# A change to a kernel

A Trainium2 kernel in raw Bass. Each change is traced through the code before it is run; then its result is given, and at the end why.

## The inputs

From the reference program:

~~~python
kernel_name = 'mk_conv_seq_d4_conv_nchw1024_r4_b827c9'
~~~

The reference program's inputs, by name, type and shape:

~~~text
x: float32 [1, 256, 32, 32]
L0_conv_mask: float32 [1, 4, 8, 8]
L0_conv_w1: float32 [64, 64, 1, 1]
L0_conv_w2: float32 [64, 16, 3, 3]
L0_conv_w3: float32 [256, 16, 1, 1]
L1_conv_w1: float32 [64, 256, 1, 1]
L1_conv_gn1_scale: float32 [64]
L1_conv_gn1_bias: float32 [64]
L1_conv_w_off: float32 [27, 64, 3, 3]
L1_conv_b_off: float32 [27]
L1_conv_w2: float32 [64, 64, 3, 3]
L1_conv_gn2_scale: float32 [64]
L1_conv_gn2_bias: float32 [64]
L1_conv_w3: float32 [256, 64, 1, 1]
L1_conv_gn3_scale: float32 [256]
L1_conv_gn3_bias: float32 [256]
L2_conv_w1: float32 [64, 256, 1, 1]
L2_conv_b1: float32 [64]
L2_conv_w_off: float32 [18, 64, 3, 3]
L2_conv_b_off: float32 [18]
L2_conv_w2: float32 [64, 64, 3, 3]
L2_conv_b2: float32 [64]
L2_conv_w3: float32 [256, 64, 1, 1]
L2_conv_b3: float32 [256]
L3_conv_theta_w: float32 [16, 256]
L3_conv_theta_b: float32 [16]
L3_conv_phi_w: float32 [16, 256]
L3_conv_phi_b: float32 [16]
L3_conv_g_w: float32 [16, 256]
L3_conv_g_b: float32 [16]
L3_conv_w_w: float32 [256, 16]
L3_conv_w_b: float32 [256]
L3_conv_bn_gamma: float32 [256]
L3_conv_bn_beta: float32 [256]
~~~

## The kernel

This version passes the check below. Parts that the changes do not touch are left out, as marked.

~~~python
from contextlib import ExitStack
import concourse.bass as bass
from concourse import mybir
F32 = mybir.dt.float32
F32R = mybir.dt.float32r
I32 = mybir.dt.int32
ALU = mybir.AluOpType
ACT = mybir.ActivationFunctionType
P = 128
C = 256
CT = C // P
H = W = 32
N = H * W
HALF = N // 2
TILES = N // P
ROWS = P // W
HID = 64
TAPS = 9
DENSE = 3
GTAPS = TAPS - DENSE
PAIRS = GTAPS // 2
CHUNKS = DENSE * TILES
PARTS = [(0, 4), (4, GTAPS)]
# ... lines 24 to 34 left out
CORNERS = 4
PATCH = CORNERS * HID
PW = W + 2
GROUPS0 = 4
G0 = HID // GROUPS0
D = 16
# ... lines 41 to 53 stand in the diff
B_C1 = 0
B_FT = [1, 0]
B_TPG = [1, 0]
B_OM = 2
B_ST = [2, 3]
B_SMALL = 3
B_OFF = 4
B_V = 0
B_V2 = 7
B_D = [4, 5]
B_Y = 6
# ... lines 65 to 67 left out
def conv_chain(nc, x_in, first_in, second_in, wb_in, out):
    with ExitStack() as ctx:
        def sb(name, shape, dt=F32):
            return ctx.enter_context(nc.sbuf_tensor(name, shape, dt))
        def sem(name):
            return ctx.enter_context(nc.semaphore(name))
# ... lines 74 to 80 left out
        fld = {}
# ... lines 82 to 86 left out
        ident = fld["ident"]
        mask_x = sb("mask_x", [HID, 8, W])
        mask = sb("mask", [P, N])
        w1bd = sb("w1bd", [P, CT, GROUPS0, G0])
        w2s = sb("w2s", [P, TAPS, 2, HID], F32R)
# ... lines 92 to 121 stand in the diff
        near_x = sb("near_x", [P, N])
        w2bd = (near_x[:, 0:TAPS * HID]
                .rearrange("p (t g o) -> p t g o", t=TAPS, g=GROUPS0))
        hat_x = sb("hat_x", [P, DENSE, N])
        mod_x = m0
        near_y = sb("near_y", [P, HRING, N])
        S_own = sb("S", [P, N])
        S = [S_own[:], x0[:, 0, :], x0[:, 1, :], mask[:]]
# ... lines 130 to 137 left out
        zeros = sb("zeros", [P, P])
# ... lines 139 to 145 left out
        ps = ctx.enter_context(nc.psum_tensor("ps", [P, 8, 512], F32))
# ... lines 147 to 154 left out
        s_low = sem("s_low")
        s_d = sem("s_d")
        s_c1 = [sem(f"s_c1_{b}") for b in range(3)]
# ... lines 158 to 164 stand in the diff
        s_c2 = [sem(f"s_c2_{b}") for b in range(3)]
        s_hid = [sem(f"s_hid{b}") for b in range(3)]
        s_c3 = [sem(f"s_c3_{b}") for b in range(3)]
# ... lines 168 to 173 left out
        s_pow = sem("s_pow")
        s_sb = sem("s_sb")
        s_tr = sem("s_tr")
# ... lines 177 to 183 stand in the diff
        s_gw = sem("s_gw")
        s_ga = sem("s_ga")
# ... lines 186 to 192 stand in the diff
        s_free = [sem(f"s_free{n}") for n in range(len(B_D))]
        s_y = sem("s_y")
        s_nx = sem("s_nx")
        s_hx = sem("s_hx")
        s_hxm = sem("s_hxm")
        s_ny = sem("s_ny")
# ... lines 199 to 210 left out
        def half(ap, h):
            return ap[:, h * HALF:(h + 1) * HALF]
# ... lines 213 to 216 left out
        def as_rows(ap):
            return ap.rearrange("p (y x) -> p y x", x=W)
        def quarter(m, h):
            return ps[:, B_C3 + 2 * m + h, :]
        def chunks_at(u):
            return range(sum(BESIDE[:u]), sum(BESIDE[:u + 1]))
# ... lines 223 to 228 stand in the diff
        order = [(b, i, axis, h) for b in range(2) for i in range(DENSE)
                 for axis in range(0, 3 - b, 2) for h in range(2)]
        def turn(*which):
            return order.index(which) % len(B_D), order.index(which) // len(B_D)
        def table_rows(tab, part):
            rows = tab.rearrange("r s e -> (r s) e").rearrange("(t p) e -> p t e", p=P)
# ... lines 235 to 254 left out
        def _(pool):
            pool.memset(zeros[:], 0.0).then_inc(s_zero, 1)
            pool.memset(split[:].bitcast(F32), 0.0).then_inc(s_const, 1)
            for b in range(2):
                pool.memset(offw[b][:].bitcast(F32), 0.0).then_inc(s_const, 1)
            pool.memset(feat[:, N:], 0.0).then_inc(s_const, 1)
# ... lines 261 to 266 left out
            def gathers(b):
                pool.wait_ge(s_tab[b], 32)
                for t in range(TILES):
                    done = b * TILES + t
                    if t % (TILES // 2) == 0:
                        pool.wait_ge(s_idx, 2 * b + t // (TILES // 2) + 1)
# ... lines 273 to 279 stand in the diff
                        ).then_inc(s_gather[b][t][int(k >= PARTS[1][0])], 16)
            power(1, P, 1)
# ... lines 282 to 287 left out
        def _(dve):
            steps = [0]
            bias_steps = [0]
            def then(ins):
                steps[0] += 1
                ins.then_inc(s_d, 1)
                dve.wait_ge(s_d, steps[0])
            def channel_stats(p, m, parts):
                for i in range(m):
                    then(dve.bn_aggr(mv[0:p, i, :], st[0:p, i, 0:parts, :].rearrange("p a b -> p (a b)")))
                for i in range(m):
                    ins = dve.scalar_tensor_tensor(out=mv[0:p, i, 1:2], in0=mv[0:p, i, 0:1],
                                                   scalar=mv[0:p, i, 0:1], in1=mv[0:p, i, 1:2],
                                                   op0=ALU.mult, op1=ALU.add)
                    ins.then_inc(s_mv, 1) if i == m - 1 else then(ins)
            def scale_bias(norm, p, m, mean, gamma, beta):
# ... lines 304 to 306 left out
                for i in range(m):
                    dve.scalar_tensor_tensor(out=nb[0:p, i:i + 1], in0=nb[0:p, i:i + 1],
                                             scalar=sc[0:p, i:i + 1], in1=beta[:, i:i + 1],
                                             op0=ALU.mult, op1=ALU.add).then_inc(s_sb, 1)
                bias_steps[0] += m
                dve.wait_ge(s_sb, bias_steps[0])
            def group_norm(norm, p, m, gamma, beta):
# ... lines 314 to 320 left out
                dve.tensor_scalar(var[0:p, 0:m], var[0:p, 0:m], -1.0, EPS, ALU.mult,
                                  ALU.add).then_inc(s_var, 1)
# ... lines 323 to 326 left out
            dve.tensor_tensor(w1bd[:], w1c[:, :, None, :].to_broadcast([P, CT, GROUPS0, G0]),
                              w1m[:, :, :, None].to_broadcast([P, CT, GROUPS0, G0]),
                              ALU.mult).then_inc(s_wbd, 1)
# ... lines 330 to 339 left out
            dve.tensor_tensor(w2s[:, :, 1], w2, w2s[:, :, 0].bitcast(F32),
                              ALU.subtract).then_inc(s_wbd, 1)
            dve.tensor_tensor(w3bd[:], fld["w3c"][:, None, :].to_broadcast([P, GROUPS0, HID]),
                              fld["w3m"][:, :, None].to_broadcast([P, GROUPS0, HID]),
                              ALU.mult).then_inc(s_wbd, 1)
            dve.wait_ge(s_const, 6)
            for h in range(2):
# ... lines 347 to 349 left out
                dve.scalar_tensor_tensor(out=half(m0[0:HID], h), in0=half(m0[0:HID], h), scalar=0.0,
                                         in1=half(mask[0:HID], h), op0=ALU.max,
                                         op1=ALU.mult).then_inc(s_masked, 1)
            dve.wait_ge(s_masked, 2)
            for h in range(2):
                dve.wait_ge(s_hi[0], h + 1)
                dve.tensor_tensor(split[HID:P, half_rows(h), 1:1 + W], as_rows(half(m0[0:HID], h)),
# ... lines 357 to 380 stand in the diff
                dve.wait_ge(s_low, h + 1)
                then(dve.tensor_tensor(half(m0[0:HID], h), ps[0:HID, B_OM + h, :],
                                       half(m0[0:HID], h), ALU.add))
                dve.scalar_tensor_tensor(out=hid[0][side(h)], in0=half(m0[0:HID], h), scalar=0.0,
                                         in1=half(mask[0:HID], h), op0=ALU.max,
                                         op1=ALU.mult).then_inc(s_hid[0], 1)
# ... lines 387 to 392 left out
            def split_image(b):
                for h in range(2):
                    rows = slice(1 + h * H // 2, 1 + (h + 1) * H // 2)
# ... lines 396 to 400 left out
                    dve.tensor_tensor(split[HID:P, rows, 1:1 + W], src, hi.bitcast(F32),
                                      ALU.subtract).then_inc(s_lo[b], 1)
            def weigh(b):
                dve.wait_ge(s_V, 3 * b + 3)
                dve.tensor_scalar(V2[:].rearrange("p t e -> p (t e)"), ps[:, B_V2, :], -1.0, None,
                                  ALU.mult).then_inc(s_weigh, 1)
                dve.tensor_reduce(VS[:, 2], ps[:, B_V2, :].rearrange("p (t e) -> p e t", e=HID),
                                  mybir.AxisListType.X, ALU.add).then_inc(s_weigh, 1)
                dve.tensor_scalar(V[:].rearrange("p t d e -> p (t d e)"),
                                  ps[:, B_V:B_V + 2, :].rearrange("p h n -> p (h n)"), -1.0, None,
                                  ALU.mult).then_inc(s_weigh, 1)
                dve.tensor_reduce(VS[:, 0:2].rearrange("p d e -> p (d e)"),
# ... lines 413 to 468 stand in the diff
                dve.wait_ge(s_hx, i + 1)
                for h in range(2):
                    n, count = turn(0, i, 2, h)
                    dve.wait_ge(s_free[n], count + 1)
                dve.tensor_tensor(hat_x[:, i], hat_x[:, i], mod_x[:], ALU.mult).then_inc(s_hxm, 1)
                dve.wait_ge(s_hxm, i + 1)
            def taps_and_corners(b):
                def product(c):
                    cd = b * CHUNKS + c
                    if c % TILES == 0:
                        if b == 0:
                            modulate(c // TILES)
                        else:
                            dve.wait_ge(s_hx, DENSE + c // TILES + 1)
                    dve.wait_ge(s_ny, cd + 1)
                    if cd >= SRING:
                        dve.wait_ge(s_dense, cd - SRING + 1)
                    dve.scalar_tensor_tensor(out=S[cd % SRING], in0=near_y[:, cd % HRING], scalar=1.0,
                                             in1=hat_x[:, c // TILES], op0=ALU.min,
                                             op1=ALU.mult).then_inc(s_S, 1)
                for u in range(UNITS):
                    chunks = list(chunks_at(u + 1))
# ... lines 491 to 497 stand in the diff
                    dve.tensor_tensor(
                        GW[:, :, k0:k1].rearrange("p c k e -> p k c e"),
                        G[:, (b * TILES + t) % RING, k0:k1].rearrange("p k (c e) -> p k c e", e=HID),
                        w.rearrange("p (k c) -> p k c", c=CORNERS)[:, :, :, None]
                        .to_broadcast([P, k1 - k0, CORNERS, HID]), ALU.mult).then_inc(s_gw, 1)
# ... lines 503 to 505 left out
                    dve.tensor_tensor(GA[:, :, k0:k1], GW[:, 0:2, k0:k1], GW[:, 2:4, k0:k1],
                                      ALU.add).then_inc(s_ga, 1)
# ... lines 508 to 512 left out
                    dve.tensor_tensor(GS[:, t % 2, k0:k1], GA[:, 0, k0:k1], GA[:, 1, k0:k1],
                                      ALU.add).then_inc(s_gs, 1)
# ... lines 515 to 530 left out
            for h, m in QUARTERS:
                dve.scalar_tensor_tensor(out=half(x2[:, m, :], h), in0=quarter(m, h),
                                         scalar=sc[:, m:m + 1], in1=half(x1[:, m, :], h),
                                         op0=ALU.mult, op1=ALU.add).then_inc(s_t[1], 1)
# ... lines 535 to 537 left out
            for q, (h, m) in enumerate(LAST_QUARTERS):
                if m:
                    dve.wait_ge(s_c3[2], q + 1)
                    dve.tensor_scalar(half(x3[:, m, :], h), quarter(m, h), fld["b2b3"][:, m:m + 1], 0.0,
                                      ALU.add, ALU.max).then_inc(s_xd[2], 1)
            for h in range(2):
                dve.wait_ge(s_pgm, h + 1)
                tiles = slice(h * TILES // 2, (h + 1) * TILES // 2)
# ... lines 546 to 552 left out
            dve.tensor_copy(at_w[0:D, :], ps[0:D, B_SMALL, 0:C]).then_inc(s_at, 1)
# ... lines 554 to 558 left out
            dve.tensor_scalar(var[:], mv[:, :, 1], EPS, None, ALU.add).then_inc(s_var, 1)
            scale_bias(4, P, CT, mv[:, :, 0], fld["bns"], fld["bnb"])
            for h in range(2):
                dve.scalar_tensor_tensor(out=half(yo[:, 1, :], h), in0=quarter(1, h),
                                         scalar=sc[:, 1:2], in1=half(x3[:, 1, :], h),
                                         op0=ALU.mult, op1=ALU.add).then_inc(s_finD, 1)
                dve.wait_ge(s_finA, h + 1)
                dve.tensor_tensor(half(yo[:, 0, :], h), half(yo[:, 0, :], h), half(x3[:, 0, :], h),
                                  ALU.add).then_inc(s_yo[0], 1)
        @block.scalar
        def _(act):
# ... lines 570 to 577 left out
            for h in range(2):
                act.wait_ge(s_c2[0], h + 1)
                act.activation(half(m0[0:HID], h), ps[HID:P, B_OM + h, :], ACT.Copy).then_inc(s_low, 1)
# ... lines 581 to 584 left out
            def features(b, scale, bias):
                act.wait_ge(s_c1[b], 1)
                for h in range(2):
                    act.activation(half(feat, h), ps[side(h), B_C1, :], ACT.Relu,
                                   scale=1.0 if scale is None else scale[side(h), 0:1],
                                   bias=bias[side(h), 0:1]).then_inc(s_pad[b], 1)
            def sampling(b):
# ... lines 592 to 594 left out
                for h in range(2):
                    act.wait_ge(s_omc, 2 * b + h + 1)
                    act.activation(half(om_sb, h), ps[0:2 * SLOT, B_OFF + h, :],
                                   ACT.Copy).then_inc(s_omA, 1)
                for h in range(2):
# ... lines 600 to 611 stand in the diff
                done = b * DENSE + i
                if b:
                    act.wait_ge(s_S, (i + 1) * TILES)
                if done:
                    act.wait_ge(s_hx, done)
                for h in range(2):
# ... lines 618 to 624 stand in the diff
                act.activation(hat_x[:, i], near_x[:], ACT.Relu, scale=-1.0, bias=1.0).then_inc(s_hx, 1)
            def prepare_modulation(b, i):
                if i:
                    act.wait_ge(s_hxm, i)
# ... lines 629 to 636 stand in the diff
                        prepare_x(b, i)
                    if axis == 2:
                        prepare_modulation(b, i)
            def chunk(b, c):
                cd = b * CHUNKS + c
                if c % TILES == 0:
                    act.wait_ge(s_y, 2 * (b * DENSE + c // TILES + 1))
# ... lines 644 to 650 stand in the diff
                               bias=fld["b2b2"][side(h)]).then_inc(s_hid[2], 1)
            def result(h):
                act.wait_ge(s_c3[2], LAST_QUARTERS.index((h, 0)) + 1)
                act.activation(half(x3[:, 0, :], h), quarter(0, h), ACT.Relu,
                               bias=fld["b2b3"][:, 0:1]).then_inc(s_xa[2], 1)
            def phi_g(h):
# ... lines 657 to 663 stand in the diff
                        chunk(b, c)
                    if u == UNITS - 1 and b:
                        hidden(0)
                    t, part = divmod(u, len(PARTS))
                    act.wait_ge(s_st, b * UNITS + u + 1)
                    q = PART_PAIRS[part]
# ... lines 670 to 677 left out
            act.activation(hid[1][:], ps[:, B_C1, :], ACT.Relu,
                           scale=sc[:, 0:1], bias=nb[:, 0:1]).then_inc(s_hid[1], 2)
            for q, (h, m) in enumerate(QUARTERS):
                act.wait_ge(s_t[1], q + 1)
                act.activation(half(x2[:, m, :], h), half(x2[:, m, :], h), ACT.Relu,
                               bias=nb[:, m:m + 1]).then_inc(s_xd[1] if h else s_xa[1], 1)
# ... lines 684 to 691 left out
            for h in range(2):
                act.activation(half(th[0:D], h), ps[0:D, B_TPG[h], :], ACT.Identity,
                               bias=fld["thb"][0:D]).then_inc(s_th, 1)
            act.wait_ge(s_sb, 1 + 1 + CT + CT)
            for h in range(2):
                act.activation(half(yo[:, 0, :], h), quarter(0, h), ACT.Identity,
                               scale=sc[:, 0:1], bias=nb[:, 0:1]).then_inc(s_finA, 1)
                act.wait_ge(s_finD, h + 1)
                act.activation(half(yo[:, 1, :], h), half(yo[:, 1, :], h), ACT.Identity,
                               bias=nb[:, 1:2]).then_inc(s_yo[1], 1)
        @block.tensor
        def _(pe):
# ... lines 704 to 706 left out
            def conv1(b, weights, src, ready):
                for t in range(CT):
                    for h in range(2):
                        pe.wait_ge(ready[h], t + 1)
                        mm = pe.matmul(ps[side(h), B_C1, :], weights[:, t, :], half(src[:, t, :], h),
                                       start=(t == 0), stop=(t == CT - 1))
                mm.then_inc(s_c1[b], 1)
# ... lines 714 to 727 left out
            def features(b):
                for t in range(TILES):
                    for side in range(2):
# ... lines 731 to 736 left out
                        tr = pe.transpose(ps[:, B_FT[t // (TILES // 2)], at:at + HID],
                                          feat[:, first_col:first_col + P], ident[0:HID, 0:HID])
                    if t % (TILES // 2) == TILES // 2 - 1:
                        tr.then_inc(s_tr, 1)
                keep_clock(7, IDLE[10 + b])
                pe.wait_ge(s_offw, b + 1)
# ... lines 743 to 764 stand in the diff
                pe.matmul(quarter(m, h), fld["b2w3"][side(h), m * P:(m + 1) * P], hid[2][side(h)],
                          start=False, stop=True).then_inc(s_c3[2], 1)
            def deform(b, weights, dense_weights):
                w = weights.rearrange("p (q o) -> p q o", o=HID)
                for h in range(2):
                    pe.wait_ge(s_ftA if h else s_ftD, b + 1)
                    for t in range(4):
                        mm = pe.matmul(ps[:, B_V + h, t * P:(t + 1) * P],
                                       feat[:, (4 * h + t) * P:(4 * h + t + 1) * P],
                                       dense_weights[0:HID, 0:2 * HID], start=True, stop=True)
                    mm.then_inc(s_V, 1)
                if b:
                    pe.wait_ge(s_ny, CHUNKS)
                for t in range(TILES):
                    mm = pe.matmul(ps[:, B_V2, t * HID:(t + 1) * HID], feat[:, t * P:(t + 1) * P],
                                   dense_weights[0:HID, 2 * HID:], start=True, stop=True)
                mm.then_inc(s_V, 1)
                def positions(u):
                    for i, axis in prepared_at(u, b):
                        for h in range(2):
                            if axis == 1:
                                dst, full = ps[:, B_Y + h, :], s_y
                                if b + i:
                                    pe.wait_ge(s_ny, b * CHUNKS + i * TILES)
                                if i == 0:
                                    pe.wait_ge(s_weigh, 4 * b + 2)
                            else:
                                n, count = turn(b, i, axis, h)
                                dst, full = ps[:, B_D[n], :], s_full[n]
# ... lines 794 to 806 stand in the diff
                    i, t = divmod(c, TILES)
                    if t == 0:
# ... lines 809 to 813 left out
                    for h in range(2):
                        mm = pe.matmul(ps[side(h), B_C1, :], V2[:, t, :] if i == 2 else V[:, t, i, :],
                                       half(S[(b * CHUNKS + c) % SRING], h), start=False,
                                       stop=(c == CHUNKS - 1 and h == 0))
                        if c == CHUNKS - 1 and h == 0:
                            mm.then_inc(s_c2[b + 1], 1)
                    mm.then_inc(s_dense, 1)
                def pairs(u):
                    return PART_PAIRS[u % 2]
                def contract(u):
                    t = u // len(PARTS)
                    pe.wait_ge(s_sT, b * UNITS + u + 1)
                    for q in pairs(u):
                        mm = pe.matmul(ps[side(t // 4), B_C1, t % 4 * P:(t % 4 + 1) * P], w[:, q, :],
                                       sT[:, t % 2, q], start=False, stop=(u == UNITS - 1 and q == PAIRS - 1))
# ... lines 829 to 835 stand in the diff
                    i = u - (UNITS - len(RESIDUAL))
                    return QUARTERS[sum(RESIDUAL[:i]):sum(RESIDUAL[:i + 1])] if i >= 0 else []
                for u in range(UNITS):
# ... lines 839 to 842 left out
                    t, part = divmod(u, len(PARTS))
# ... lines 844 to 852 left out
                    for q in pairs(u):
                        mm = pe.transpose(ps[:, B_ST[part], q % 2 * P:(q % 2 + 1) * P],
                                          GS[:, t % 2, 2 * q:2 * q + 2, :].rearrange("p k e -> p (k e)"), ident)
                    mm.then_inc(s_st, 1)
# ... lines 857 to 864 left out
            def theta_phi_g(h):
                first = [m for half_of, m in LAST_QUARTERS if half_of == h]
                for i in first:
                    pe.wait_ge(s_xd[2] if i else s_xa[2], h + 1)
                    mm = pe.matmul(ps[0:4 * D, B_TPG[h], :], tpgw[:, i, :], half(x3[:, i, :], h),
                                   start=(i == first[0]), stop=(i == first[-1]))
                mm.then_inc(s_tpg, 1)
# ... lines 872 to 881 left out
            for t in range(CT):
                pe.wait_ge(s_x[t], 16)
                for h in range(2):
                    mm = pe.matmul(ps[0:HID, B_C1 + h, :], w1bd[:, t].rearrange("p g o -> p (g o)"),
# ... lines 886 to 890 left out
            for h in range(2):
                for k in range(TAPS):
# ... lines 893 to 895 left out
                    mm = pe.matmul(ps[:, B_OM + h, :], w2s[:, k].rearrange("p s o -> p (s o)"),
# ... lines 897 to 929 left out
            for t in range(TILES):
                mm = pe.matmul(ps[0:D, B_SMALL, 0:D], pg[:, t, D:2 * D], pg[:, t, 0:D],
                               start=(t == 0), stop=(t == TILES - 1))
            mm.then_inc(s_mtm, 1)
            keep_clock(7, IDLE[15])
            pe.wait_ge(s_mt, 1)
            pe.matmul(ps[0:D, B_SMALL, 0:C], mt[:], fld["www"][0:D], start=True, stop=True).then_inc(s_atm, 1)
# ... lines 937 to 943 left out
def constants():
    import numpy as np
    p = np.arange(P)
    w1m = np.zeros((P, CT, GROUPS0), np.float32)
    for t in range(CT):
# ... lines 949 to 972 stand in the diff
    at = 0
    for name, n in fields:
        a = parts[name]
        a = a.reshape(a.shape[0], -1)
# ... lines 977 to 979 left out
def lay_out(i):
    import numpy as np
    def col(v):
        return v.reshape(-1, P).T
    def twice(v):
# ... lines 985 to 990 stand in the diff
        return w.reshape(HID, HID, TAPS)[:, :, GTAPS:].transpose(1, 2, 0)
    def pairs(w):
        w = w.reshape(HID, HID, TAPS).transpose(2, 1, 0)[:GTAPS]
        return w.reshape(PAIRS, P, HID).transpose(1, 0, 2)
    def both(w):
        return np.concatenate([w.reshape(C, HID).T, w.reshape(C, HID).T])
    def rows(v):
        return np.broadcast_to(v.reshape(1, -1), (P, v.size))
    xy = [2 * k + 1 for k in range(TAPS)] + [2 * k for k in range(TAPS)]
    w1 = i["L0_conv_w1"].reshape(CT, 2, G0, HID).transpose(1, 3, 0, 2).reshape(P, CT * G0)
    m = i["L0_conv_mask"].reshape(GROUPS0, 64)
    w3 = i["L0_conv_w3"].reshape(GROUPS0, HID, G0).transpose(0, 2, 1).reshape(HID, HID)
    w2 = taps(i["L0_conv_w2"].reshape(GROUPS0, G0, G0, 3, 3).transpose(1, 0, 2, 3, 4)
              .reshape(G0, HID, 3, 3))
# ... lines 1005 to 1019 stand in the diff
                                         i["L3_conv_phi_w"], i["L3_conv_g_w"]])),
        "pgb": rows(np.concatenate([i["L3_conv_phi_b"], i["L3_conv_g_b"]])),
        "thb": i["L3_conv_theta_b"].reshape(D, 1),
        "www": i["L3_conv_w_w"].T, "bns": col(i["L3_conv_bn_gamma"]), "bnb": col(i["L3_conv_bn_beta"]),
    })
    return {"x": i["x"].reshape(CT, P, N), "first": pack(FIRST, parts), "second": pack(SECOND, parts),
# ... lines 1026 to 1039 left out
~~~

## The check

Each version is built for the chip and then run in the instruction-level simulator with its race detector on. The run must end, and the outputs must be finite and agree with the reference within bounds. A version can fail by a data race, a semaphore race, a deadlock, NaN or inf, wrong values, a read of memory that it has not written, or a refusal by the build. The simulator fills memory that was never written with NaN and refuses most reads of bytes that still belong to an earlier tile.

## Change 1, to the kernel above

~~~diff
--- before.py
+++ after.py
@@ -41,13 +41,15 @@
 EPS = 1e-5
 MAGIC = 1.5 * 2.0 ** 23
 SLOT = 32
+OM = 27
+PICK = 3 * GTAPS
 RING = 5
 FIRST = [("w1c", CT * G0), ("w1m", CT * GROUPS0), ("mask", 64), ("w2c", TAPS * G0),
          ("w2m", GROUPS0), ("w3c", HID), ("w3m", GROUPS0), ("ident", P)]
-SECOND = [("g2", P), ("g8", P), ("base", 3 * TILES * TAPS), ("dbase", 3 * CHUNKS), ("sel", 3 * DENSE), ("ramp", W + P),
-          ("b1w1", CT * HID), ("b1off", TAPS * 27), ("b1boff", 27), ("b1w2", PAIRS * HID), ("b1wd", DENSE * HID), ("b1w3", C),
+SECOND = [("g2", P), ("g8", P), ("own", 1 + TILES), ("sel", 3 * DENSE), ("ramp", 2 * W), ("pick", PICK),
+          ("b1w1", CT * HID), ("b1off", (TAPS + 1) * OM), ("b1w2", PAIRS * HID), ("b1wd", DENSE * HID), ("b1w3", C),
           ("gn1s", 1), ("gn1b", 1), ("gn2s", 1), ("gn2b", 1), ("gn3s", CT), ("gn3b", CT),
-          ("b2w1", CT * HID), ("b2off", TAPS * 18), ("b2boff", 18), ("b2w2", PAIRS * HID), ("b2wd", DENSE * HID), ("b2w3", C),
+          ("b2w1", CT * HID), ("b2off", (TAPS + 1) * OM), ("b2w2", PAIRS * HID), ("b2wd", DENSE * HID), ("b2w3", C),
           ("b2b1", 1), ("b2b2", 1), ("b2b3", CT),
           ("tpgw", CT * 4 * D), ("pgb", 2 * D), ("thb", 1), ("www", C),
           ("bns", CT), ("bnb", CT)]
@@ -92,30 +94,29 @@
         w3bd = sb("w3bd", [P, GROUPS0, HID])
         feat = sb("feat", [HID, N + W])
         split = sb("split", [P, PW, PW], F32R)
-        offw = [sb(f"offw{b}", [P, TAPS, 4, SLOT], F32R) for b in range(2)]
+        offw = [sb(f"offw{b}", [P, TAPS + 1, 2, SLOT], F32R) for b in range(2)]
+        aux_own = sb("aux", [P, N], F32R)
+        aux = aux_own[HID:HID + 4]
         om_sb = sb("om_sb", [2 * SLOT, N])
         om_split = sb("om_split", [P, N], F32R)
         m0 = sb("m0", [P, N])
         hid = 3 * [sb("hid", [P, HALF])]
         feat_t = sb("feat_t", [P, TILES, 2, HID])
-        bias_pos = [sb(f"bias_pos{b}", [P, 3, TILES, TAPS]) for b in range(2)]
-        pos = sb("pos", [P, 3, TILES * TAPS])
-        low = sb("low", [P, 2, TILES * TAPS])
-        row_y = sb("row_y", [P, TILES * TAPS])
-        dist = sb("dist", [P, 2, TILES * TAPS])
-        absd = sb("absd", [P, 2, 2, TILES * TAPS])
-        hat = sb("hat", [P, 2, 2, TILES * TAPS])
-        sig = sb("sig", [P, TILES * TAPS])
-        corner_w = sb("corner_w", [P, TILES * TAPS * CORNERS])
-        hat_m = sb("hat_m", [P, 2, TILES * TAPS])
-        idx = [sb(f"idx{b}", [P, TILES * TAPS], I32) for b in range(2)]
+        NP = TILES * GTAPS
+        low = sb("low", [P, TILES, 2 * GTAPS])
+        row_y = sb("row_y", [P, NP])
+        dist = sb("dist", [P, TILES, 2 * GTAPS])
+        absd = sb("absd", [P, 2, 2, NP])
+        hat = sb("hat", [P, 2, 2, NP])
+        sig = sb("sig", [P, NP])
+        corner_w = sb("corner_w", [P, NP * CORNERS])
+        hat_m = sb("hat_m", [P, 2, NP])
+        idx = [sb(f"idx{b}", [P, NP], I32) for b in range(2)]
         G = sb("G", [P, RING, GTAPS, PATCH])
         GW = sb("GW", [P, CORNERS, GTAPS, HID])
         GA = sb("GA", [P, 2, GTAPS, HID])
         GS = sb("GS", [P, 2, GTAPS, HID])
-        dbias = [sb(f"dbias{b}", [P, 3, DENSE, TILES]) for b in range(2)]
         sel = sb("sel", [P, DENSE, 3, P], F32R)
-        ramp = sb("ramp", [1, W + P], F32R)
         V = sb("V", [P, TILES, 2, HID])
         V2 = sb("V2", [P, TILES, HID])
         VS = sb("VS", [P, DENSE, HID])
@@ -158,7 +159,7 @@
         s_pad = [sem(f"s_pad{b}") for b in range(3)]
         s_hi = [sem(f"s_hi{b}") for b in range(3)]
         s_lo = [sem(f"s_lo{b}") for b in range(3)]
-        s_bpos = sem("s_bpos")
+        s_aux = sem("s_aux")
         s_offw = sem("s_offw")
         s_omA = sem("s_omA")
         s_omc = sem("s_omc")
@@ -177,7 +178,7 @@
         s_om = sem("s_om")
         s_ftA, s_ftD = sem("s_ftA"), sem("s_ftD")
         s_tab = [sem(f"s_tab{b}") for b in range(2)]
-        s_pos, s_idx, s_dist, s_abs = sem("s_pos"), sem("s_idx"), sem("s_dist"), sem("s_abs")
+        s_idx, s_dist, s_abs = sem("s_idx"), sem("s_dist"), sem("s_abs")
         s_hat, s_sig, s_w4 = sem("s_hat"), sem("s_sig"), sem("s_w4")
         s_gather = [[[sem(f"s_gather{b}_{t}_{part}") for part in range(len(PARTS))]
                      for t in range(TILES)] for b in range(2)]
@@ -186,7 +187,6 @@
         s_gs = sem("s_gs")
         s_sel = sem("s_sel")
         s_omhi, s_omlo = sem("s_omhi"), sem("s_omlo")
-        s_dbias = sem("s_dbias")
         s_V = sem("s_V")
         s_weigh = sem("s_weigh")
         s_full = [sem(f"s_full{n}") for n in range(len(B_D))]
@@ -223,6 +223,10 @@
         def prepared_at(u, b):
             return [(i, axis) for i in range(DENSE) for axis in range(3 - b)
                     if PREPARE[i][axis] == u]
+        def pixels_om(h):
+            return ps[:, B_OM + h, 0:TILES // 2 * PICK].rearrange("p (t o) -> p t o", o=PICK)
+        def places(h):
+            return pixels_om(h)[:, :, 0:2 * GTAPS]
         QUARTERS = [(h, m) for m in range(CT) for h in range(2)]
         OUT_QUARTERS = [(h, m) for h in range(2) for m in range(CT)]
         LAST_QUARTERS = [(0, 1), (0, 0), (1, 0), (1, 1)]
@@ -273,7 +277,7 @@
                     if done >= RING:
                         pool.wait_ge(s_gw, len(PARTS) * (done - RING + 1))
                     for k in range(GTAPS):
-                        n = t * TAPS + k
+                        n = t * GTAPS + k
                         pool.indirect_dma_start(
                             out=G[:, done % RING, k, :], out_offset=None, in_=table[b],
                             in_offset=bass.IndirectOffsetOnAxis(ap=idx[b][:, n:n + 1], axis=1),
@@ -357,24 +361,15 @@
                                   split[0:HID, half_rows(h), 1:1 + W].bitcast(F32),
                                   ALU.subtract).then_inc(s_lo[0], 1)
             dve.wait_ge(s_second, 16)
-            base = fld["base"].rearrange("p (a t k) -> p a t k", a=3, k=TAPS)
             dve.tensor_copy(sel[:].rearrange("p d a q -> p (d a) q"),
                             fld["sel"][:, :, None].to_broadcast([P, 3 * DENSE, P])).then_inc(s_sel, 1)
-            dve.tensor_copy(ramp[:], fld["ramp"][0:1, :]).then_inc(s_sel, 1)
-            dbase = fld["dbase"].rearrange("p (a d t) -> p a d t", a=3, d=DENSE)
+            dve.tensor_tensor(as_rows(aux), fld["ramp"][HID:HID + 4, None, 0:W].to_broadcast([4, H, W]),
+                              fld["ramp"][HID:HID + 4, W:2 * W, None].to_broadcast([4, H, W]),
+                              ALU.add).then_inc(s_aux, 1)
             def offset_operands(b):
-                bo = fld[f"b{b + 1}boff"].rearrange("p (a k) -> p a k", k=TAPS)
-                dve.tensor_tensor(dbias[b][:, 0:3 - b], dbase[:, 0:3 - b],
-                                  bo[:, 0:3 - b, GTAPS:, None].to_broadcast([P, 3 - b, DENSE, TILES]),
-                                  ALU.add).then_inc(s_dbias, 1)
-                n = (3 - b) * TAPS
-                for a in range(3 - b):
-                    dve.tensor_tensor(bias_pos[b][:, a], base[:, a],
-                                      bo[:, a, None, :].to_broadcast([P, TILES, TAPS]),
-                                      ALU.add).then_inc(s_bpos, 1)
-                w = fld[f"b{b + 1}off"].rearrange("p (t o) -> p t o", o=n)
-                then(dve.tensor_copy(offw[b][:, :, 0, 0:n], w))
-                dve.tensor_tensor(offw[b][:, :, 1, 0:n], w, offw[b][:, :, 0, 0:n].bitcast(F32),
+                w = fld[f"b{b + 1}off"].rearrange("p (t o) -> p t o", o=OM)
+                then(dve.tensor_copy(offw[b][:, :, 0, 0:OM], w))
+                dve.tensor_tensor(offw[b][:, :, 1, 0:OM], w, offw[b][:, :, 0, 0:OM].bitcast(F32),
                                   ALU.subtract).then_inc(s_offw, 1)
             offset_operands(0)
             for h in range(2):
@@ -413,56 +408,48 @@
                                   ps[:, B_V:B_V + 2, :].rearrange("p h (t e) -> p e (h t)", e=2 * HID),
                                   mybir.AxisListType.X, ALU.add).then_inc(s_weigh, 1)
             def sampling(b):
-                axes = 3 - b
                 dve.wait_ge(s_tr, 2 * b + 2)
                 dve.tensor_copy(feat_t[:, TILES // 2:].rearrange("p j s e -> p (j s e)"),
                                 ps[:, B_FT[1], :]).then_inc(s_ftD, 1)
                 if b:
                     dve.wait_ge(s_w4, 1)
-                if not b:
-                    dve.wait_ge(s_bpos, 5)
-                for h in range(2):
-                    om = (ps[:, B_OM + h, 0:TILES * SLOT]
-                          .rearrange("p (t s o) -> p t s o", s=2, o=SLOT))
+                for h in range(2):
+                    n = slice(h * NP // 2, (h + 1) * NP // 2)
                     tiles = slice(h * TILES // 2, (h + 1) * TILES // 2)
-                    n = slice(h * TILES // 2 * TAPS, (h + 1) * TILES // 2 * TAPS)
                     dve.wait_ge(s_om, 2 * b + h + 1)
-                    out_pos = pos[:, 0:axes, n].rearrange("p a (t k) -> p t a k", k=TAPS)
-                    for part, other in enumerate((bias_pos[b][:, 0:axes, tiles]
-                                                  .rearrange("p a t k -> p t a k"), out_pos)):
-                        dve.tensor_tensor(
-                            out_pos,
-                            om[:, :, part, 0:axes * TAPS].rearrange("p t (a k) -> p t a k", k=TAPS),
-                            other, ALU.add).then_inc(s_pos, 1)
-                        dve.wait_ge(s_pos, 4 * b + 2 * h + part + 1)
-                    then(dve.tensor_scalar(low[:, :, n], pos[:, 0:2, n], -0.5, 0.0, ALU.add, ALU.max))
-                    then(dve.tensor_scalar(low[:, :, n], low[:, :, n], MAGIC, MAGIC + W - 2,
+                    then(dve.tensor_scalar(low[:, tiles], places(h), -0.5, 0.0, ALU.add, ALU.max))
+                    then(dve.tensor_scalar(low[:, tiles], low[:, tiles], MAGIC, MAGIC + W - 2,
                                            ALU.add, ALU.min))
-                    then(dve.tensor_scalar(row_y[:, n], low[:, 1, n], MAGIC, float(W),
+                    then(dve.tensor_scalar(row_y[:, n].rearrange("p (t k) -> p t k", k=GTAPS),
+                                           low[:, tiles, GTAPS:], MAGIC, float(W),
                                            ALU.subtract, ALU.mult))
-                    dve.scalar_tensor_tensor(out=idx[b][:, n], in0=low[:, 0, n], scalar=MAGIC,
-                                             in1=row_y[:, n], op0=ALU.subtract,
-                                             op1=ALU.add).then_inc(s_idx, 1)
+                    dve.scalar_tensor_tensor(out=idx[b][:, n].rearrange("p (t k) -> p t k", k=GTAPS),
+                                             in0=low[:, tiles, 0:GTAPS], scalar=MAGIC,
+                                             in1=row_y[:, n].rearrange("p (t k) -> p t k", k=GTAPS),
+                                             op0=ALU.subtract, op1=ALU.add).then_inc(s_idx, 1)
                 for h in range(2):
                     dve.wait_ge(s_omhi, 2 * b + h + 1)
                     dve.tensor_tensor(half(om_split[2 * SLOT:], h), half(om_sb, h),
                                       half(om_split[0:2 * SLOT], h).bitcast(F32),
                                       ALU.subtract).then_inc(s_omlo, 1)
-                dve.scalar_tensor_tensor(out=dist[:], in0=low[:], scalar=MAGIC, in1=pos[:, 0:2],
-                                         op0=ALU.subtract, op1=ALU.subtract).then_inc(s_dist, 1)
+                for h in range(2):
+                    tiles = slice(h * TILES // 2, (h + 1) * TILES // 2)
+                    dve.scalar_tensor_tensor(out=dist[:, tiles], in0=low[:, tiles], scalar=MAGIC,
+                                             in1=places(h), op0=ALU.subtract,
+                                             op1=ALU.subtract).then_inc(s_dist, 1)
                 weigh(b)
                 dve.wait_ge(s_hat, b + 1)
                 hy = hat[:, :, 1, :]
                 if b == 0:
-                    dve.wait_ge(s_sig, 1)
+                    dve.wait_ge(s_sig, 2)
                     then(dve.tensor_tensor(hat_m[:], hat[:, :, 1, :],
-                                           sig[:, None, :].to_broadcast([P, 2, TILES * TAPS]), ALU.mult))
+                                           sig[:, None, :].to_broadcast([P, 2, NP]), ALU.mult))
                     hy = hat_m[:]
                 w4 = corner_w[:].rearrange("p (n x y) -> p n x y", x=2, y=2)
                 hx = hat[:, :, 0, :]
                 dve.tensor_tensor(
-                    w4, hx.rearrange("p r n -> p n r")[:, :, :, None].to_broadcast([P, TILES * TAPS, 2, 2]),
-                    hy.rearrange("p r n -> p n r")[:, :, None, :].to_broadcast([P, TILES * TAPS, 2, 2]),
+                    w4, hx.rearrange("p r n -> p n r")[:, :, :, None].to_broadcast([P, NP, 2, 2]),
+                    hy.rearrange("p r n -> p n r")[:, :, None, :].to_broadcast([P, NP, 2, 2]),
                     ALU.mult).then_inc(s_w4, 1)
                 dve.wait_ge(s_w4, b + 1)
             def modulate(i):
@@ -491,7 +478,7 @@
                     t, part = divmod(u, len(PARTS))
                     k0, k1 = PARTS[part]
                     done = b * UNITS + u
-                    w = corner_w[:, (t * TAPS + k0) * CORNERS:(t * TAPS + k1) * CORNERS]
+                    w = corner_w[:, (t * GTAPS + k0) * CORNERS:(t * GTAPS + k1) * CORNERS]
                     dve.wait_ge(s_gather[b][t][part], 16 * (k1 - k0))
                     if done >= 2:
                         dve.wait_ge(s_gs, done - 1)
@@ -600,12 +587,15 @@
                     act.wait_ge(s_omA, 2 * b + h + 1)
                     act.activation(half(om_split[0:2 * SLOT], h), half(om_sb, h),
                                    ACT.Copy).then_inc(s_omhi, 1)
+                act.wait_ge(s_dist, 2 * b + 2)
                 if b == 0:
-                    act.wait_ge(s_pos, 4)
-                    act.activation(sig[:], pos[:, 2], ACT.Sigmoid).then_inc(s_sig, 1)
-                act.wait_ge(s_dist, b + 1)
+                    for h in range(2):
+                        act.activation(sig[:, h * NP // 2:(h + 1) * NP // 2].rearrange("p (t k) -> p t k", k=GTAPS),
+                                       pixels_om(h)[:, :, 2 * GTAPS:], ACT.Sigmoid).then_inc(s_sig, 1)
                 for r in range(2):
-                    act.activation(absd[:, r], dist[:], ACT.Abs, bias=float(r)).then_inc(s_abs, 1)
+                    act.activation(absd[:, r].rearrange("p a (t k) -> p t a k", k=GTAPS),
+                                   dist[:].rearrange("p t (a k) -> p t a k", k=GTAPS),
+                                   ACT.Abs, bias=float(r)).then_inc(s_abs, 1)
                 act.wait_ge(s_abs, 2 * b + 2)
                 act.activation(hat[:], absd[:], ACT.Relu, scale=-1.0, bias=1.0).then_inc(s_hat, 1)
             def prepare_x(b, i):
@@ -618,7 +608,7 @@
                     n, count = turn(b, i, 0, h)
                     act.wait_ge(s_full[n], count + 1)
                     act.activation(half(near_x, h), ps[:, B_D[n], :], ACT.Abs,
-                                   bias=dbias[b][:, 0, i, 0:1]).then_inc(s_free[n], 1)
+                                   bias=fld["own"][:, 0:1]).then_inc(s_free[n], 1)
                 for h in range(2):
                     n, count = turn(b, i, 0, h)
                     act.wait_ge(s_free[n], count + 1)
@@ -629,8 +619,7 @@
                 for h in range(2):
                     n, count = turn(b, i, 2, h)
                     act.wait_ge(s_full[n], count + 1)
-                    act.activation(half(mod_x, h), ps[:, B_D[n], :], ACT.Sigmoid,
-                                   bias=dbias[b][:, 2, i, 0:1]).then_inc(s_free[n], 1)
+                    act.activation(half(mod_x, h), ps[:, B_D[n], :], ACT.Sigmoid).then_inc(s_free[n], 1)
             def prepare(b, u):
                 for i, axis in prepared_at(u, b):
                     if axis == 0:
@@ -644,7 +633,7 @@
                 if cd >= HRING:
                     act.wait_ge(s_S, cd - HRING + 1)
                 act.activation(near_y[:, cd % HRING], ps[:, B_Y:B_Y + 2, :].rearrange("p h n -> p (h n)"), ACT.Abs,
-                               bias=dbias[b][:, 1, c // TILES, c % TILES:c % TILES + 1]).then_inc(s_ny, 1)
+                               bias=fld["own"][:, 1 + c % TILES:2 + c % TILES]).then_inc(s_ny, 1)
             def hidden(h):
                 act.wait_ge(s_c2[2], h + 1)
                 act.activation(hid[2][side(h)], ps[side(h), B_C1, :], ACT.Relu,
@@ -657,7 +646,6 @@
                 act.wait_ge(s_tpg, h + 1)
                 act.activation(half(pgT, h), ps[2 * D:4 * D, B_TPG[h], :], ACT.Copy).then_inc(s_pgT, 1)
             def samples(b):
-                act.wait_ge(s_dbias, 2)
                 prepare(b, -1)
                 for u in range(UNITS):
                     for c in chunks_at(u + AHEAD):
@@ -743,22 +731,25 @@
                 def to_pixels(h):
                     pe.wait_ge(s_omA, 2 * b + h + 1)
                     for t in range(TILES // 2):
-                        om = pe.transpose(ps[:, B_OM + h, t * 2 * SLOT:(t + 1) * 2 * SLOT],
-                                          half(om_sb, h)[:, t * P:(t + 1) * P],
-                                          ident[0:2 * SLOT, 0:2 * SLOT])
+                        om = pe.matmul(ps[:, B_OM + h, t * PICK:(t + 1) * PICK],
+                                       half(om_sb, h)[:, t * P:(t + 1) * P], fld["pick"][0:2 * SLOT],
+                                       start=True, stop=True)
                     om.then_inc(s_om, 1)
                 for h in range(2):
                     for k in range(TAPS):
                         if h == 0 and k % 6 == 0:
                             pe.wait_ge(s_lo[b + 1], k // 6 + 1)
                         r = h * H // 2 + k // 3
-                        om = pe.matmul(ps[:, B_OFF + h, :],
+                        om = pe.matmul(ps[0:2 * SLOT, B_OFF + h, :],
                                        offw[b][:, k].rearrange("p s o -> p (s o)"),
                                        split[:, r:r + H // 2, k % 3:k % 3 + W],
-                                       start=(k == 0), stop=(k == TAPS - 1))
+                                       start=(k == 0), stop=False)
                         if h and k == 3:
                             to_pixels(0)
-                    om.then_inc(s_omc, 1)
+                    if not b:
+                        pe.wait_ge(s_aux, 1)
+                    pe.matmul(ps[0:2 * SLOT, B_OFF + h, :], offw[b][HID:HID + 4, TAPS].rearrange("p s o -> p (s o)"),
+                              half(aux, h), start=False, stop=True).then_inc(s_omc, 1)
                 to_pixels(1)
             def last_conv3(h, m):
                 pe.wait_ge(s_hid[2], h + 1)
@@ -794,13 +785,7 @@
                                 if count:
                                     pe.wait_ge(s_free[n], count)
                             mm = pe.matmul(dst, sel[:, i, axis, :], half(om_split, h),
-                                           start=True, stop=(axis == 2))
-                            if axis < 2:
-                                own = (ramp[:, None, 0:W] if axis == 0
-                                       else ramp[:, h * H // 2:(h + 1) * H // 2, None])
-                                mm = pe.matmul(dst, ramp[:, W:],
-                                               own.to_broadcast([1, H // 2, W]),
-                                               start=False, stop=True)
+                                           start=True, stop=True)
                             mm.then_inc(full, 1)
                 def dense(c):
                     pe.wait_ge(s_S, b * CHUNKS + c + 1)
@@ -829,7 +814,7 @@
                     if u == UNITS - 1:
                         mm.then_inc(s_c2[b + 1], 1)
                 if b == 0:
-                    pe.wait_ge(s_sel, 2)
+                    pe.wait_ge(s_sel, 1)
                 pe.wait_ge(s_omlo, 2 * b + 2)
                 positions(-1)
                 def residual_at(u):
@@ -949,24 +934,24 @@
         w1m[p, t, 2 * t + p // HID] = 1
     wm = np.zeros((P, GROUPS0), np.float32)
     wm[p, p % HID // G0] = 1
-    k = np.arange(TAPS)
-    base = np.zeros((P, 3, TILES, TAPS), np.float32)
-    t = np.arange(TILES)[None, :, None]
-    base[:, 0] = (p % W)[:, None, None] + k % 3 - 1 + 0 * t
-    base[:, 1] = (p // W)[:, None, None] + ROWS * t + k // 3 - 1
-    dbase = np.zeros((P, 3, DENSE, TILES), np.float32)
-    dbase[:, 0] = (GTAPS + np.arange(DENSE))[None, :, None] % 3 - 1 - (p % W)[:, None, None]
-    dbase[:, 1] = ((GTAPS + np.arange(DENSE))[None, :, None] // 3 - 1 - (p // W)[:, None, None]
-                   - ROWS * np.arange(TILES)[None, None, :])
+    own = np.zeros((P, 1 + TILES), np.float32)
+    own[:, 0] = -(p % W)
+    own[:, 1:] = -(p // W)[:, None] - ROWS * np.arange(TILES)
     sel = np.zeros((P, DENSE, 3), np.float32)
     for i in range(DENSE):
         for axis in range(3):
             sel[np.arange(4) * SLOT + axis * TAPS + GTAPS + i, i, axis] = 1
-    ramp = np.concatenate([np.arange(W), np.ones(P)])[None].astype(np.float32)
+    pick = np.zeros((P, PICK), np.float32)
+    for axis in range(3):
+        for k in range(GTAPS):
+            pick[np.arange(2) * SLOT + axis * TAPS + k, axis * GTAPS + k] = 1
+    ramp = np.zeros((P, 2, W), np.float32)
+    ramp[HID, 0] = ramp[HID + 3, 0] = 1
+    ramp[HID + 1, 0] = ramp[HID + 2, 1] = np.arange(W)
     return {"w1m": w1m, "w2m": wm, "w3m": wm, "ident": np.eye(P, dtype=np.float32),
             "g2": np.kron(np.ones((2, 2)), np.kron(np.eye(HID // 2), np.full((2, 2), 1 / 4))).astype(np.float32),
             "g8": np.kron(np.eye(P // 8), np.full((8, 8), 1 / 8)).astype(np.float32),
-            "base": base, "dbase": dbase, "sel": sel, "ramp": ramp}
+            "own": own, "sel": sel, "pick": pick, "ramp": ramp}
 def pack(fields, parts):
     import numpy as np
     packed = np.zeros((P, width(fields)), np.float32)
@@ -985,6 +970,17 @@
         return np.concatenate([v, v]).reshape(P, 1)
     def taps(w):
         return np.tile(w.reshape(w.shape[0], HID, TAPS).transpose(1, 2, 0), (2, 1, 1))
+    def offsets(w, bias):
+        laid = np.zeros((P, TAPS + 1, OM), np.float32)
+        n = bias.size
+        laid[:, :TAPS, :n] = taps(w)
+        k = np.arange(TAPS)
+        laid[HID + 0, TAPS, :n] = bias
+        laid[HID + 1, TAPS, 0:TAPS] = 1
+        laid[HID + 2, TAPS, TAPS:2 * TAPS] = 1
+        laid[HID + 3, TAPS, 0:TAPS] = k % 3 - 1
+        laid[HID + 3, TAPS, TAPS:2 * TAPS] = k // 3 - 1
+        return laid
     def channels(w):
         return w.reshape(w.shape[0], CT, P).transpose(2, 1, 0)
     def dense(w):
@@ -1005,15 +1001,15 @@
     parts = dict(constants())
     parts.update({
         "w1c": w1, "mask": np.tile(np.repeat(m, G0, 0), (2, 1)), "w2c": w2, "w3c": np.concatenate([w3, w3]),
-        "b1w1": channels(i["L1_conv_w1"].reshape(HID, C)), "b1off": taps(i["L1_conv_w_off"]),
-        "b1boff": rows(i["L1_conv_b_off"]), "b1w2": pairs(i["L1_conv_w2"]),
+        "b1w1": channels(i["L1_conv_w1"].reshape(HID, C)), "b1off": offsets(i["L1_conv_w_off"], i["L1_conv_b_off"]),
+        "b1w2": pairs(i["L1_conv_w2"]),
         "b1wd": dense(i["L1_conv_w2"]), "b2wd": dense(i["L2_conv_w2"]),
         "b1w3": both(i["L1_conv_w3"]),
         "gn1s": twice(i["L1_conv_gn1_scale"]), "gn1b": twice(i["L1_conv_gn1_bias"]),
         "gn2s": twice(i["L1_conv_gn2_scale"]), "gn2b": twice(i["L1_conv_gn2_bias"]),
         "gn3s": col(i["L1_conv_gn3_scale"]), "gn3b": col(i["L1_conv_gn3_bias"]),
-        "b2w1": channels(i["L2_conv_w1"].reshape(HID, C)), "b2off": taps(i["L2_conv_w_off"][xy]),
-        "b2boff": rows(i["L2_conv_b_off"][xy]), "b2w2": pairs(i["L2_conv_w2"]),
+        "b2w1": channels(i["L2_conv_w1"].reshape(HID, C)), "b2off": offsets(i["L2_conv_w_off"][xy], i["L2_conv_b_off"][xy]),
+        "b2w2": pairs(i["L2_conv_w2"]),
         "b2w3": both(i["L2_conv_w3"]),
         "b2b1": twice(i["L2_conv_b1"]), "b2b2": twice(i["L2_conv_b2"]), "b2b3": col(i["L2_conv_b3"]),
         "tpgw": channels(np.concatenate([i["L3_conv_theta_w"], i["L3_conv_theta_w"],
~~~

### Trace

1. Hunks in diff order.
 - Constants: `OM = 27`, `PICK = 18`. SECOND drops base, dbase and both boff, and adds own and pick. ramp becomes 2W columns and b*off becomes 10·27.
 - Buffers: `offw` becomes [P,10,2,32]; `aux` is added on partitions 64..67. bias_pos, pos, dbias and the ramp tile go. low/dist become [P,8,12] and the other position buffers shrink to NP = 48.
 - Semaphores: s_bpos, s_pos and s_dbias go; s_aux comes.
 - Helpers: `pixels_om(h)` and `places(h)` view bank 2+h, columns 0..71.
 - Pool: the gather index is `t * GTAPS + k`.
 - DVE: writes aux, simplifies offset_operands, and reads positions from PSUM in sampling. corner_w slices use GTAPS.
 - ACT: sig reads PSUM, absd is re-laid, biases come from `own`, and the s_dbias wait goes.
 - PE: transposes become matmuls with `pick`, an aux matmul closes each offset group, the ramp matmuls go, and s_sel needs 1.
 - Host: own, pick, ramp and offsets().

2. Does aux hold the right rows? `ramp[HID,0] = ramp[HID+3,0] = 1`, `ramp[HID+1,0]` and `ramp[HID+2,1]` are arange. The DVE adds `ramp[64:68, None, 0:W]` and `ramp[64:68, W:2W, None]` over [4,32,32]. Row 64 is 1+0, row 65 is x, row 66 is 0+y, row 67 is 1. In `offsets`, laid row 64 carries the bias, row 65 is 1 on channels 0..8, row 66 is 1 on 9..17, and row 67 carries k%3-1 and k//3-1. Pixel (x=5, y=7), tap 8, therefore gets 5+1+bias and 7+1+bias. The old base gave the same: p%W plus k%3-1, and p//W + 4t plus k//3-1. Modulation channels 18..26 get only the bias, as before. All three pieces match.

3. Is bias precision lost in F32R? `offw[..., 0, 0:OM]` is the rounded copy, and slot 1 is `w` minus it, over all ten entries, the bias rows included. Slots are 32 apart, and `pick[np.arange(2) * SLOT + axis*TAPS + k, axis*GTAPS + k] = 1` sums them. The aux values are integers up to 31. The sum is sound.

4. Is offw read before it is written? The Pool memsets the whole of each offw with s_const, and the DVE has `dve.wait_ge(s_const, 6)` ahead of its offset code. Columns 27..31 stay zero and columns 0..26 are filled for both blocks; for block 1, columns 18..26 are packed zeros. The PE has `pe.wait_ge(s_offw, b + 1)`. The stationary operand is now 2·32 = 64 columns, matching `ps[0:2 * SLOT, ...]`; ACT reads `ps[0:2 * SLOT]`, so the dropped 64 rows have no printed reader.

5. Is the aux matmul legal and ordered? Both operands start at partition 64 with K=4, a legal row start by the Trainium skill's TensorE page, and both are F32R. The output is [64,512], one bank. The group runs nine taps with `start=(k == 0), stop=False`, then aux with stop=True. Could its row tile collide with the previous K=128 matmul in that bank? The full-array matmul uses rows 64..95 as well, so the two are not disjoint row tiles that run beside each other; that page also says matmuls start and complete in program order. For b=0 the PE has `pe.wait_ge(s_aux, 1)`; later matmuls follow it on the PE. The DVE raises s_aux before offset_operands, with no dependence on PE work behind the PE's s_aux wait, so no cycle forms. s_omc still rises once per h.

6. to_pixels(0) runs inside h=1 at k==3. It waits s_omA 2b+1, which ACT gives after s_omc 2b+1, given by h=0's aux matmul already issued. No deadlock. Its four start=True matmuls write columns 0..17, 18..35, 36..53 and 54..71 of bank 2; none accumulates onto another, so clearing the bits there does no harm, and the open offset group lies in bank 5. `pick` is read after s_offw, which the DVE raised after `dve.wait_ge(s_second, 16)`.

7. Position arithmetic: NP/2 = 24 = 4 tiles × 6. For h=0, n is 0..23 and tiles 0..3; for h=1, 24..47 and 4..7. `low[:, tiles]` is [P,4,12], matching `places(h)`. row_y takes columns 6..11 and idx takes 0..5. The gather's last index is 7·6+5 = 47, in bounds. Each dependent step goes through `then`. The dist op has one PSUM input (in1) and one SBUF input, which is legal. absd is written as [t,a,k] from dist [P,8,2,6]: the same three free dims, landing at a, t·6+k. hat, sig and corner_w all use t·6+k.

8. The PSUM positions now live longer. Can the PE overwrite banks 2 and 3 before dist or sig has read them? Between to_pixels(1) and the ST transposes the printed PE code writes V in banks 0/1, V2 in 7, B_D in 4/5, B_Y in 6/7. The transposes into `B_ST` = 2, 3 consume GS, which the DVE makes from corner_w after `dve.wait_ge(s_sig, 2)`, s_hat and dist in its own queue. The PE's wait on s_gs falls in left-out lines; GS itself requires it. For b=1 no sig read occurs, and dist precedes corner_w again.

9. Can ACT and DVE read bank 2 or 3 together? ACT first takes `act.wait_ge(s_dist, 2 * b + 2)`. The two dist ops are the DVE's last reads there, followed by banks 7, 0, 1 in weigh. DVE reading bank 2 while the PE writes bank 3 is different banks. The collision question closes on s_dist.

10. Deadlock through s_dist: the DVE waits s_omhi before dist, and ACT raises s_omhi before waiting s_dist. ACT then raises s_sig twice, s_abs, s_hat; the DVE waits after weigh, which needs the PE's s_V only. Counts: s_dist 2 then 4, s_sig 2, s_abs 2 then 4. For b=1, `dve.wait_ge(s_w4, 1)` proves that ACT has finished the old dist and sig, since s_w4 follows s_hat.

11. Dense branch: `sel` picks rows axis·9+6+i of the four slots, and om now contains the absolute position. near_x is |px - p%W| with `own[:, 0]`, and near_y uses -(p//W) - 4t at column 1+t; t=7 reads column 8 of 9. These equal dbias plus ramp before. Modulation bias already sits in om. Splitting a value near 32 into a rounded part and its remainder keeps far more than the check needs.

12. Removed ACT wait on s_dbias: what orders ACT's read of `own` after the second load? ACT waited s_dist, which the DVE raised after its s_second wait, so the order holds transitively. sel's single increment matches `pe.wait_ge(s_sel, 1)`.

13. SBUF shrinks: offw alone falls from 4608 to 2560 bytes per copy, while aux adds 4096 and the position and bias buffers disappear. No sum is needed.

14. The riskiest new access is the late PSUM reading of banks 2 and 3, closed by `act.wait_ge(s_dist, 2 * b + 2)` and by the s_sig wait ahead of corner_w. No fault survives; the version is expected to pass, the remaining doubt lying in the left-out PE lines.

Verdict before the run: it passes the check (chance of passing: 85 in 100).

### Result

The version passed the check. It also gave the right result on a Trainium2 chip.

## Why change 1 passed

A near version failed with a data race:

~~~text
PsumBankConflict: PSUM bank conflict (core 0): Activation READ(ps) and the earlier DVE READ(ps) both use PSUM bank 2, partitions 0-31, and nothing orders them: the earlier instruction is DVE instruction #40 and engine Activation is only synchronized with DVE instructions through #38.
Prior Instruction I-474 : DVE TensorScalarPtr wait:S[s_om]>=1 out=[dt.float32@low_set:[[96, 128], [1, 48]]] in=[dt.float32@ps_set+1024:[[4096, 128], [18, 4], [1, 12]], -0.5, 0] op0=AluOpType.add reverse0=False op1=AluOpType.max reverse1=False apply_transpose=False is_tensor_scalar_addr=False is_scalar_tensor_tensor=False is_tensor_tensor_scan=False negate_second_output=False  update:S[s_d]++1
[cut]
~~~

From that version to this one:

~~~diff
--- before.py
+++ after.py
@@ -588,10 +588,9 @@
                     act.activation(half(om_split[0:2 * SLOT], h), half(om_sb, h),
                                    ACT.Copy).then_inc(s_omhi, 1)
+                act.wait_ge(s_dist, 2 * b + 2)
                 if b == 0:
-                    act.wait_ge(s_om, 2)
                     for h in range(2):
                         act.activation(sig[:, h * NP // 2:(h + 1) * NP // 2].rearrange("p (t k) -> p t k", k=GTAPS),
                                        pixels_om(h)[:, :, 2 * GTAPS:], ACT.Sigmoid).then_inc(s_sig, 1)
-                act.wait_ge(s_dist, 2 * b + 2)
                 for r in range(2):
                     act.activation(absd[:, r].rearrange("p a (t k) -> p t a k", k=GTAPS),
~~~

The place most open to breakage is the new double use of PSUM banks 2 and 3. The change leaves the sampling positions in PSUM: DVE reads them through `places(h)` for `low` and again for `dist`, and ACT reads the modulation columns through `pixels_om(h)[:, :, 2 * GTAPS:]`. Before, ACT read `pos[:, 2]` in SBUF.

`act.wait_ge(s_dist, 2 * b + 2)` ahead of the Sigmoid keeps it right. The two `dist` ops are the last DVE reads of those banks in a `sampling` call, and the earlier `low` reads finish first because `then` makes DVE wait for them.

The near version put `act.wait_ge(s_om, 2)` there and the `s_dist` wait after the Sigmoid. `s_om` says that PE has filled the banks, so it does not order ACT after DVE's `low` and `dist` reads of them. The message shows it: the prior instruction waits `S[s_om]>=1`, reads `ps_set+1024` (2 × 512 fp32, so bank 2) and updates `s_d`. That is the first `low` op of h = 0, and the Activation READ meets it unordered.

The rule is that two engines may not access one bank and quadrant together, reads included, even at disjoint columns. The message applies it and the Trainium skill's PSUM page states it. By that page the chip raises `PSUM_COLLISION` if the two reads overlap in time; no chip run of the near version is shown.

The trace in hindsight. The forecast was right. Step 9 decided it: it asked whether ACT and DVE could read bank 2 or 3 together and closed that on the `s_dist` wait, the very line whose position separates the two versions. Step 10 showed the wait cannot hang: ACT raises `s_omhi` before it waits. 

Step 8 (PE's wait before the `B_ST` transposes) and step 5 (what DVE waits for before `s_aux`) rested partly on left-out lines. Step 11's claim about split precision was a judgement. The pass settles it for the check's inputs, and the correct chip run agrees.

To carry over. When a change makes a second engine read a PSUM bank directly instead of an SBUF copy, check that its read is ordered against the other engine's reads of that bank and quadrant, and not only after the matmul that filled it.
